# A change to a kernel

A Trainium2 kernel in raw Bass. Each change is traced through the code before it is run; then its result is given, and at the end why.

## The inputs

From the reference program:

~~~python
kernel_name = 'mk_macaron_d1_jaxref_r4_9a4957'
~~~

The reference program's inputs, by name, type and shape:

~~~text
L0_attn_x: float32 [4, 1024, 256]
L0_attn_ln_w: float32 [256]
L0_attn_ln_b: float32 [256]
L0_attn_W_in: float32 [256, 1120]
L0_attn_conv_w: float32 [4, 1, 544]
L0_attn_conv_b: float32 [544]
L0_attn_A_log: float32 [64]
L0_attn_Dp: float32 [64]
L0_attn_dt_bias: float32 [64]
L0_attn_rms_w: float32 [512]
L0_attn_W_out: float32 [512, 256]
L0_ffn_router_w: float32 [8, 256]
L0_ffn_w1: float32 [8, 256, 512]
L0_ffn_w2: float32 [8, 512, 256]
~~~

## The kernel

This version passes the check below. Parts that the changes do not touch are left out, as marked.

~~~python
import math
from contextlib import ExitStack
import concourse.bass as bass
from concourse import mybir
F32, F16, U8 = mybir.dt.float32, mybir.dt.float16, mybir.dt.uint8
U32, I32 = mybir.dt.uint32, mybir.dt.int32
ALU = mybir.AluOpType
ACT = mybir.ActivationFunctionType
AX = mybir.AxisListType
ds = bass.ds
P = 128
B, T, D = 4, 1024, 256
E, HID = 8, 512
QT = P // B
NT = B * T // P
KD, KH = D // P, HID // P
HT = NT // 2
CAP = HT * P + P
TILES = (2 * HT * P + E * (P - 1)) // P
NS = 48
WSCALE = 64.0
# ... lines 22 to 25 left out
DI, DS_, DC, NH = 512, 16, 4, 64
HP = DI // NH
NB = DI // P
C_ID, C_HALF, C_QM, C_IOTA, C_ECAP, C_TAB, C_OCT, C_TOK, C_PAD = range(9)
GT_, NG = 4, 8
HG = NG // 2
PACK, THREE = 8, 3
XIN, YB, HB = 8, 3, 3
ROW = 2 * D + 6
SPARE = TILES - 2 * HT
# ... lines 36 to 42 stand in the diff
ASCALE = 128.0
A_LOG_MAX = 88.0
LOG1P = ((0.4144192636013031, -0.962152361869812, 0.0742628201842308),
# ... lines 46 to 48 left out
C_W = [P, P, QT, E, E, NS, NS, 2 * (NT + 1), 2 * TILES]
C_OFF = [sum(C_W[:i]) for i in range(len(C_W) + 1)]
V_LNW, V_LNB, V_CW, V_CB, V_RMS, V_DTB, V_DP, V_AL = range(8)
V_W = [KD, KD, (NB + 1) * DC, NB + 1, NB, NH, NB, NH]
V_OFF = [sum(V_W[:i]) for i in range(len(V_W) + 1)]
def uses(ring, place):
# ... lines 55 to 73 stand in the diff
            return ctx.enter_context(nc.sbuf_tensor(name, shape, dt))
        def sem(name):
            return ctx.enter_context(nc.semaphore(name))
# ... lines 77 to 83 left out
        X = sb("X", [P, NT * D])
        rw = sb("rw", [P, KD * E])
        cst = sb("cst", [P, C_OFF[-1]])
        cst16 = sb("cst16", [P, 6 * P], F16)
        def const(i, n=None):
            return cst[:, C_OFF[i]:C_OFF[i] + (n or C_W[i])]
# ... lines 90 to 100 left out
        used = [0]
# ... lines 102 to 108 left out
        used[0] = 0
# ... lines 110 to 115 left out
        lg = sb("lg", [P, GT_ * E])
        mx = sb("mx", [P, GT_ * E])
        ix = sb("ix", [P, GT_ * E], U32)
        ixf = sb("ixf", [P, 2 * GT_])
        oh = sb("oh", [P, 2 * GT_ * E])
        ohb = [sb(f"ohb{p}", [P, GT_ * E], F16) for p in range(2)]
        dm = [sb(f"dm{p}", [P, GT_]) for p in range(2)]
        ed = [sb(f"ed{p}", [P, GT_]) for p in range(2)]
        den = sb("den", [P, GT_])
        rk = sb("rk", [P, GT_ * E])
        prod = sb("prod", [P, 2 * GT_ * E])
        counted = [sb(f"counted{p}", [P, E]) for p in range(2)]
        slotf = sb("slotf", [P, 2 * GT_])
        sloti = [sb(f"sloti{p}", [P, 2 * GT_], U32) for p in range(4)]
        didx = sb("didx", [P, NIDX], U32)
        place = [sb(f"place{p}", [P, 3 * NTAKE]) for p in range(2)]
        wts = sb("wts", [P, 2 * NT])
        zrow = sb("zrow", [P, ROW], F16)
        cnt = sb("cnt", [P, E])
        padi = [sb(f"padi{p}", [1, E], I32) for p in range(2)]
        nti = sb("nti", [P, E], I32)
        ntf = sb("ntf", [P, 2 * E])
        cum = sb("cum", [P, E])
        skip = sb("skip", [P, E])
        tabf = [sb(f"tabf{p}", [P, 2 * NS]) for p in range(2)]
        pairf = sb("pairf", [1, NS // THREE])
        tabi = [sb(f"tabi{p}", [1, NS // THREE], I32) for p in range(2)]
        octf = sb("octf", [1, NS + NS // PACK])
        octi = [sb(f"octi{p}", [1, NS // PACK], I32) for p in range(2)]
        used[0] = 0
# ... lines 146 to 159 stand in the diff
        yg = [sb(f"yg{p}", [P, 2 * D]) for p in range(2)]
        st = sb("st", [P, 6 * GT_])
        used[0] = 0
# ... lines 163 to 166 left out
        used[0] = experts_end
        diagD = carve(DI)
        upto = carve(QT * P, F16)
        used[0] = 0
# ... lines 171 to 187 left out
        negA = sb("negA", [P, NH])
# ... lines 189 to 198 left out
        v_ = sb("v_", [P, NH])
        vabs = sb("vabs", [P, NH])
        e_ = sb("e_", [P, NH])
        sq = sb("sq", [P, len(LOG1P) * NH])
        centre = sb("centre", [P, len(LOG1P)])
        q_ = sb("q_", [P, NH])
        a_ = sb("a_", [P, NH])
        dt_ = [sb(f"dt{p}", [P, NH]) for p in range(2)]
# ... lines 207 to 210 left out
        ma = sb("ma", [P, 6 + 2 + 2 + 2 + 2])
        mss = sb("mss", [P, 3])
        s = {}
        def S(name):
            if name not in s:
                s[name] = sem(name)
            return s[name]
        def hold(eng, name):
            eng.sem_inc(S(f"held_{name}"), 1)
        def until(routing, label):
            for at in routing:
                if at == label:
                    return
        def Xk(k):
            return X[:, ds(k * D, D)] if not isinstance(k, int) else X[:, k * D:(k + 1) * D]
        def tail(t):
            return t[:, 2 * D:ROW].bitcast(F32)
        def row(t, k, n):
            return t[:, ds(k * n, n)]
        xv = a["x"].rearrange("b (k t) d -> k b t d", t=QT)
        ov = out.rearrange("b (k t) d -> k b t d", t=QT)
        NCHUNK = E
        def sync_load(sp):
# ... lines 234 to 258 stand in the diff
            return n, w["h"][:, at:at + 512], w["l"][:, at:at + 512], stage[n % NSTAGE][:, j * 512:(j + 1) * 512]
        def split_high(act, k):
            n, hi, lo, raw = weight_part(k)
            act.wait_ge(S(f"stage_in{n % NSTAGE}"), 16 * (n // NSTAGE + 1))
            act.activation(hi, raw, ACT.Copy, scale=WSCALE).then_inc(S("high_done"), 1)
        def split_low(dve, k):
            n, hi, lo, raw = weight_part(k)
            dve.wait_ge(S("high_done"), k + 1)
            m = dve.scalar_tensor_tensor(out=lo, in0=raw, scalar=WSCALE, in1=hi, op0=ALU.mult, op1=ALU.subtract)
# ... lines 268 to 279 stand in the diff
                by_half = rwf[:, :].rearrange("p (c two e) -> p c two e", two=2, e=E)
                dve.scalar_tensor_tensor(out=by_half[:, :, 1], in0=rw[:, :].rearrange("p (c e) -> p c e", e=E), scalar=WSCALE,
                                         in1=by_half[:, :, 0], op0=ALU.mult, op1=ALU.subtract).then_inc(S("rw_low"), 1)
# ... lines 283 to 300 stand in the diff
                dve.wait_ge(S("rstd"), g0 + g + 1)
                for h in range(2):
                    q = 2 * g0 + pair(g, h)
                    for x in range(2):
                        k = g * GT_ + 2 * h + x
                        m = dve.tensor_scalar(xh[q % 4][:, x * D:(x + 1) * D], Xk(k), row(mv, k, 2)[:, 0:1], row(rstd, k, 1),
                                              ALU.subtract, ALU.mult)
                    m.then_inc(S("xh"), 1)
            def low(g):
                d = drow[g % HG].rearrange("p (j c) -> p j c", c=ROW)
                for h in range(2):
                    q = 2 * g0 + pair(g, h)
                    dve.wait_ge(S("hi"), q + 1)
                    dve.tensor_tensor(d[:, 2 * h:2 * h + 2, D:2 * D], xh[q % 4].rearrange("p (j c) -> p j c", c=D),
                                      d[:, 2 * h:2 * h + 2, 0:D], ALU.subtract).then_inc(S("lo"), 1)
            oh4 = oh[:, :].rearrange("p (j two e) -> p j two e", two=2, e=E)
# ... lines 317 to 404 stand in the diff
            stats(1)
            yield ("stats", 1)
            if r:
                dve.wait_ge(S("m_intra"), NT)
            norm(0)
            low(0)
            for g in range(NG):
                if g + 2 < NG:
                    stats(g + 2)
                    yield ("stats", g + 2)
                if g + 1 < NG:
                    norm(g + 1)
                    yield ("norm", g + 1)
                choose(g)
                yield ("choose", g)
                if g + 1 < NG:
                    low(g + 1)
                    yield ("low", g + 1)
                place_rows(g)
# ... lines 424 to 434 stand in the diff
        logit_ps, rank_ps = banks[2][:, 0:GT_ * 2 * E], banks[3][:, 0:(GT_ + 1) * E]
        def route_act(act, r):
            g0 = r * NG
            if r == 0:
                act.wait_ge(S("const_in"), 48)
                by_half = rwf[:, :].rearrange("p (c two e) -> p c two e", two=2, e=E)
                act.activation(by_half[:, :, 0], rw[:, :].rearrange("p (c e) -> p c e", e=E), ACT.Copy, scale=WSCALE)\
                    .then_inc(S("rw_high"), 1)
            def turned_rows(g):
                for h in range(2):
                    q = 2 * g0 + pair(g, h)
# ... lines 446 to 449 left out
            def rows(g):
                d = drow[g % HG].rearrange("p (j c) -> p j c", c=ROW)
                if g0 + g >= HG:
                    act.wait_ge(S(f"scat_{g % HG}"), 16 * 2 * GT_ * ((g0 + g) // HG))
# ... lines 454 to 461 left out
            def ratio(g):
                act.wait_ge(S("dm"), g0 + g + 1)
                act.activation(ed[g % 2][:, :], dm[g % 2][:, :], ACT.Exp, scale=1.0 / WSCALE).then_inc(S("ed"), 1)
# ... lines 465 to 481 left out
        def route_pe(pe, r):
            g0 = r * NG
# ... lines 484 to 486 left out
            def turned_rows(g):
                for h in range(2):
# ... lines 489 to 493 left out
                    for x in range(2):
                        for c in range(2 * KD):
                            at = (2 * h + x) * ROW + c * P
# ... lines 497 to 499 left out
            def logits(g):
                for h in range(2):
                    q = 2 * g0 + pair(g, h)
                    pe.wait_ge(S("xt"), q + 1)
                    if g0 + g:
                        pe.wait_ge(S("ohb"), g0 + g)
# ... lines 506 to 512 left out
            def ranks(g):
                pe.wait_ge(S("ohb"), g0 + g + 1)
                if g0 + g:
                    pe.wait_ge(S("slot"), g0 + g)
# ... lines 517 to 537 left out
        def route_pool(pool, r):
            g0 = r * NG
# ... lines 540 to 542 left out
            def power_of(g):
                pool.wait_ge(S("var"), g0 + g + 1)
                hold(pool, "pool")
                pool.tensor_tensor(row(rstd, g, GT_), row(var, g, GT_), row(mhalf, g, GT_), ALU.pow).then_inc(S("rstd"), 1)
            def spare(p):
                hold(pool, "pool")
                for i in range(SPARE):
                    pool.dma_start(disp[p][E * CAP + i * P:E * CAP + (i + 1) * P, :], zrow[:, :]).then_inc(S(f"spare{p}"), 16)
# ... lines 551 to 553 left out
            if r == 0:
# ... lines 555 to 558 left out
                pool.tensor_copy(tail(zrow)[:, 0:2], const(C_TOK)[:, 2 * NT:]).then_inc(S("zrow_set"), 1)
# ... lines 560 to 562 left out
            for g in range(NG):
                if g + 2 < NG:
                    power_of(g + 2)
                    yield ("power", g + 2)
                pool.wait_ge(S("slot"), g0 + g + 1)
                pool.wait_ge(S("lo"), 2 * g0 + pair(g, 1) + 1)
                pool.wait_ge(S("tok"), g0 + g + 1)
                hold(pool, "pool")
                for i in range(2 * GT_):
                    j = i // 2
                    pool.indirect_dma_start(disp[g // HG], bass.IndirectOffsetOnAxis(ap=sloti[g % HG][:, i:i + 1], axis=0),
                                            drow[g % HG][:, j * ROW:(j + 1) * ROW], None).then_inc(S(f"scat_{g % HG}"), 16)
                    yield ("sent", g, i)
        def pads(eng, q, experts):
            eng.wait_ge(S("zrow_set"), 2)
            eng.wait_ge(S("pad"), q + 1)
# ... lines 579 to 585 stand in the diff
                if t % THREE == 0:
                    words[0] = sp.value_load(tabi[q % 2][0:1, t // THREE:t // THREE + 1], min_val=0, max_val=UNITS ** THREE - 1)
                unit = words[0] >> (UNITS.bit_length() - 1) * (t % THREE)
                if t % THREE < THREE - 1:
                    unit = unit & (UNITS - 1)
                reg = sp.alloc_register(f"row_{q}_{t}")
                sp.reg_add(reg, sp.to_reg(sp.snap(unit * P)), 0)
                return sp.snap(reg, donate=True, min_val=0, max_val=E * CAP + (SPARE - 1) * P)
            for s in range(2 * TILES):
# ... lines 595 to 601 stand in the diff
                    sp.wait_ge(S("padded"), 16 * E * (q + 1))
# ... lines 603 to 608 stand in the diff
                    sp.wait_ge(S("didx"), late * NTAKES + was // NTAKE + 1)
                i = t % XIN
                sp.dma_start(xTh[i].rearrange("p (c t) -> p c t", t=P), disp[p][ds(at, P), 0:2 * D], transpose=True)\
                    .then_inc(S(f"xin_{i}"), 16)
                sp.dma_start(xtail[i], disp[p][ds(at, P), 2 * D:ROW]).then_inc(S(f"xin_{i}"), 16)
                if r and p and LATE <= t < LATE + HT:
# ... lines 615 to 624 stand in the diff
                pool.wait_ge(S("ysb"), n + 1)
                hold(pool, "pool")
                pool.indirect_dma_start(ychosen, bass.IndirectOffsetOnAxis(ap=didx[:, t % NIDX:t % NIDX + 1], axis=0),
# ... lines 628 to 637 stand in the diff
                p, t = s // TILES, s % TILES
                if t == 0:
                    pe.wait_ge(S("table"), 2 * r + p + 1)
                    pe.wait_ge(S("stage_used"), 4 * NCHUNK)
                if t % PACK == 0:
                    w = t // PACK
                    words[p, w] = pe.value_load(octi[p][0:1, w:w + 1], min_val=0, max_val=E ** PACK - 1)
                e = (words[p, t // PACK] >> (3 * (t % PACK))) & (E - 1)
                base[s] = pe.to_reg(pe.snap(e * STEP, min_val=0, max_val=(E - 1) * STEP))
            def places(s, offsets, at):
                regs = [pe.alloc_register(f"w_{r}_{s}_{at}_{o}") for o in offsets]
                for reg, o in zip(regs, offsets):
                    pe.reg_add(reg, base[s], at + o)
                return {o: pe.snap(reg, donate=True, min_val=at + o, max_val=at + o + (E - 1) * STEP,
# ... lines 652 to 682 left out
            for s in range(2 * TILES + 3):
                if s < 2 * TILES:
                    expert(s)
                if 1 <= s <= 2 * TILES:
# ... lines 687 to 689 left out
                if s - 1 in PE_AT:
                    until(routing, PE_AT[s - 1])
        def up_ps(n):
# ... lines 693 to 706 stand in the diff
                if n >= 2 and n % 2 == 0:
                    act.wait_ge(S("hq"), n // 2)
                act.activation(hr[n % 2][:, :], up_ps(n)[:, :], ACT.Relu, scale=1.0 / WSCALE).then_inc(S("hr"), 1)
# ... lines 710 to 717 left out
            def yout(s):
                n = 2 * r * TILES + s
# ... lines 720 to 723 left out
            for s in range(2 * TILES + 2):
                if s < 2 * TILES:
                    relu(s)
                if s >= 2:
# ... lines 728 to 742 stand in the diff
                    dve.wait_ge(S(f"xin_{t % XIN}"), 32 * (t // XIN + 1 + q * uses(XIN, t % XIN)))
                    if q or t >= NIDX:
                        n = (q, t - NIDX) if t >= NIDX else (q - 1, before_tile(NIDX, t))
# ... lines 746 to 761 stand in the diff
                    if n >= 2:
                        dve.wait_ge(S("hl"), n - 1)
                    dve.tensor_tensor(hq[0][:, :], hr[0][:, :], hr[0][:, :], ALU.mult).then_inc(S("hq"), 1)
                    dve.wait_ge(S("hq"), n // 2 + 1)
                else:
                    dve.wait_ge(S("hq_act"), n // 2 + 1)
                dve.wait_ge(S("hh"), n + 1)
# ... lines 769 to 775 stand in the diff
                if t % NTAKE == 1:
# ... lines 777 to 784 stand in the diff
            for p in range(YB):
                eng.wait_ge(S(f"yst_{p}"), 16 * len(range(p, (q + 1) * TILES, YB)))
# ... lines 787 to 790 left out
        def combine_sync(sp):
            all_stored(sp, 3)
            for k in range(HT, NT):
                combine_load(sp, k)
        def combine(dve, k):
            y = yl[k % NYL]
            dve.wait_ge(S(f"yl_{k % NYL}"), 16 * (k // NYL + 1))
            dve.scalar_tensor_tensor(out=Xk(k), in0=y[:, 0:D], scalar=row(wts, 2 * k, 1), in1=Xk(k),
                                     op0=ALU.mult, op1=ALU.add).then_inc(S("xhalf"), 1)
            dve.wait_ge(S("xhalf"), k + 1)
            dve.scalar_tensor_tensor(out=Xk(k), in0=y[:, D:2 * D], scalar=row(wts, 2 * k + 1, 1), in1=Xk(k),
                                     op0=ALU.mult, op1=ALU.add).then_inc(S("yl_used"), 1)
# ... lines 803 to 805 left out
        def store_rows(act, g):
            n = NT // 8
            act.wait_ge(S("yl_used"), n * (g + 1))
            for b in range(B):
                act.dma_start(out[b].rearrange("(k t) d -> t k d", t=QT)[:, g * n:(g + 1) * n, :],
                              X[b * QT:(b + 1) * QT, g * n * D:(g + 1) * n * D].rearrange("t (k d) -> t k d", d=D))\
                    .then_inc(S("stored"), 16)
# ... lines 813 to 829 left out
        def after(eng, name, count):
            if count > 0:
                eng.wait_ge(S(name), count)
# ... lines 833 to 837 left out
        v_ps = banks[0][:, 2 * P:2 * P + NH]
        sums_ps = banks[0][:, 2 * P + NH:2 * P + 3 * NH + NH // 2]
# ... lines 840 to 846 stand in the diff
                dve.memset(centre[:, n:n + 1], c)
            dve.memset(one[:, :], 1.0)
            dve.tensor_copy(rest_of_bias[:, :], vc(V_DTB)[0:1, :]).then_inc(S("m_one"), 1)
            for n in range(3):
# ... lines 851 to 854 left out
                dve.tensor_tensor(rest_of_bias[:, :], rest_of_bias[:, :], part, ALU.subtract).then_inc(S("m_one"), 1)
            dve.tensor_scalar(negA[:, :], vc(V_AL), A_LOG_MAX, None, ALU.min).then_inc(S("m_alog"), 1)
            for j in range(NB):
                dve.tensor_scalar(wo[:, j * D:(j + 1) * D], wo[:, j * D:(j + 1) * D], vc(V_RMS, j, 1), None, ALU.mult)\
                    .then_inc(S("m_wo"), 1)
            for j in range(NB):
                dve.tensor_scalar(diagD[:, j * P:(j + 1) * P], ident, vc(V_DP, j, 1), 0.5, ALU.mult, ALU.mult)\
                    .then_inc(S("m_wo"), 1)
# ... lines 863 to 877 stand in the diff
                dve.wait_ge(S("m_ra"), k + 1)
                after(dve, "m_xm", k)
                dve.tensor_scalar(xn[:, :], Xk(k), ma[:, 6:7], ma[:, 11:12], ALU.subtract, ALU.mult).then_inc(S("m_xn"), 1)
                dve.tensor_scalar(ma[:, 12:13], ma[:, 10:11], 1.0, None, ALU.add).then_inc(S("m_shift"), 1)
                dve.scalar_tensor_tensor(out=ma[:, 13:14], in0=ma[:, 6:7], scalar=-1.0, in1=ma[:, 10:11],
# ... lines 883 to 902 stand in the diff
                dve.wait_ge(S("m_Ub"), k + 1)
                for c in range(DC - 1):
                    for j in range(NB + 1):
# ... lines 906 to 908 left out
                        dve.scalar_tensor_tensor(out=o, in0=taps(p, c, QT)[:, j], scalar=vc(V_CW, j * DC + c, 1), in1=o,
                                                 op0=ALU.mult, op1=ALU.add).then_inc(S("m_tap"), 1)
            def silu(k):
                p = k % 2
                dve.wait_ge(S("m_th"), k + 1)
                dve.scalar_tensor_tensor(out=th[:, :], in0=th[:, :], scalar=1.0, in1=cv[p][:, :],
                                         op0=ALU.add, op1=ALU.mult).then_inc(S("m_si"), 1)
            def masked(k):
                n = B * DS_
                dve.wait_ge(S("m_si"), k + 1)
                dve.tensor_tensor(bm[:, :], th[0:n, NB * P:], const(C_HALF)[0:n, :], ALU.mult).then_inc(S("m_g"), 1)
                dve.tensor_tensor(cm[k % 2][0:n, :], th[n:2 * n, NB * P:], const(C_HALF)[n:2 * n, :], ALU.mult)\
                    .then_inc(S("m_g"), 1)
            def own_batch(k):
                dve.wait_ge(S("m_g"), 2 * (k + 1))
                dve.tensor_reduce(cmc[k % 2][:, :], cm[k % 2][0:B * DS_, :].rearrange("p (b t) -> p t b", b=B),
                                  mybir.AxisListType.X, ALU.add).then_inc(S("m_cmc"), 1)
            def pairs(k):
                dve.wait_ge(S("m_cbp"), k + 1)
                dve.tensor_tensor(cb[k % 2][:, :], cb_ps, const(C_QM), ALU.mult).then_inc(S("m_cb"), 1)
# ... lines 929 to 933 left out
            def gate_in(k):
                dve.wait_ge(S("m_tz"), k + 1)
                dve.scalar_tensor_tensor(out=gz[k % 2][:, :], in0=tz[:, :], scalar=1.0, in1=banks[3][:, :],
                                         op0=ALU.add, op1=ALU.mult).then_inc(S("m_gz"), 1)
# ... lines 938 to 961 left out
            def gate(k):
# ... lines 963 to 965 left out
                dve.tensor_tensor(G[:, :], yi[p][:, :], gz[p][:, :], ALU.mult).then_inc(S("m_G"), 1)
# ... lines 967 to 1001 left out
        def mamba_pool(pool, routing):
# ... lines 1003 to 1006 left out
            def deviation(k):
                pool.wait_ge(S("m_va"), k + 1)
                hold(pool, "pool")
                pool.tensor_tensor(ma[:, 10:12], ma[:, 8:10], mhalf[:, 0:2], ALU.pow).then_inc(S("m_ra"), 1)
# ... lines 1011 to 1019 left out
            def add_out(k):
                pool.wait_ge(S("m_x"), k + 1)
                pool.wait_ge(S("m_xm"), k + 1)
                pool.dma_start(Xk(k), xo[k % 2][:, :], accum_op=ALU.add).then_inc(S("m_xout"), 16)
            def add_carried(k):
                pool.wait_ge(S("m_yd"), k + 1)
                pool.wait_ge(S("m_yi"), k + 1)
                pool.dma_start(yi[k % 2][:, :], yc[:, :], accum_op=ALU.add).then_inc(S("m_car"), 16)
            def add_state(k):
                pool.wait_ge(S("m_hn"), k + 1)
                pool.wait_ge(S("m_Hd"), k + 1)
                pool.dma_start(Hs[:, :], hn[:, :], accum_op=ALU.add).then_inc(S("m_state"), 16)
            def add_turned(k):
# ... lines 1033 to 1035 left out
                pool.dma_start(yi[p][:, :], turned_y[p * P:(p + 1) * P, :], accum_op=ALU.add).then_inc(S("m_sum"), 16)
            def add_choice(k, j):
                pool.wait_ge(S("m_yg"), 2 * k + j + 1)
                after(pool, "m_xsum", 16 * (2 * k + j))
                pool.dma_start(Xk(k), yg[k % 2][:, j * D:(j + 1) * D], accum_op=ALU.add).then_inc(S("m_xsum"), 16)
# ... lines 1041 to 1090 left out
        def mamba_act(act, routing):
            act.wait_ge(S("m_in"), 16 * 6)
            act.wait_ge(S("m_alog"), 2)
            act.activation(negA[:, :], negA[:, :], ACT.Exp).then_inc(S("m_expA"), 1)
            def choices(k):
                p = k % 2
                act.wait_ge(S(f"yg_{p}"), 16 * (k // 2 + 1))
                for j in range(2):
                    act.activation(yg[p][:, j * D:(j + 1) * D], yg[p][:, j * D:(j + 1) * D], ACT.Identity,
                                   scale=row(wts, 2 * k + j, 1)).then_inc(S("m_yg"), 1)
            def sums(k):
                act.wait_ge(S("m_ep"), k + 1)
                after(act, "m_Hd", k)
                act.activation(ee[:, :], sums_ps, ACT.Exp, scale=1.0 / ASCALE).then_inc(S("m_ee"), 1)
# ... lines 1105 to 1122 left out
            def shifted(k):
                act.wait_ge(S("m_shift"), 2 * (k + 1))
                act.activation(Xk(k), Xk(k), ACT.Identity, scale=ma[:, 12:13], bias=ma[:, 13:14]).then_inc(S("m_xm"), 1)
# ... lines 1126 to 1143 left out
            def steps(k):
# ... lines 1145 to 1147 left out
                act.activation(v_[:, :], v_ps, ACT.Copy).then_inc(S("m_v"), 1)
# ... lines 1149 to 1241 left out
        def mamba_pe(pe, routing):
# ... lines 1243 to 1252 left out
            def sums(k):
# ... lines 1254 to 1258 left out
                for r in range(2):
                    rows = slice(r * B * DS_, (r + 1) * B * DS_)
# ... lines 1261 to 1267 left out
            def inter(k):
# ... lines 1269 to 1271 left out
                for r in range(2):
                    rows = slice(r * B * DS_, (r + 1) * B * DS_)
# ... lines 1274 to 1423 left out
        def _(pool):
            routing = route_pool(pool, 0)
            experts_store(pool, 0, routing)
            routing = route_pool(pool, 1)
            mamba_pool(pool, routing)
# ... lines 1429 to 1439 stand in the diff
            routing = route_pe(pe, 0)
            experts_pe(pe, 0, routing)
            routing = route_pe(pe, 1)
# ... lines 1443 to 1468 left out
def kernel(**inputs):
# ... lines 1470 to 1476 left out
    cw = g["attn_conv_w"][:, 0, channels].reshape(DC, NB + 1, P).transpose(2, 1, 0).reshape(P, -1)
    cbias = g["attn_conv_b"][channels].reshape(NB + 1, P).T
    rows = [np.broadcast_to(g[n], (P, NH)) for n in ("attn_dt_bias", "attn_A_log")]
# ... lines 1480 to 1497 left out
~~~

## The check

Each version is built for the chip and then run in the instruction-level simulator with its race detector on. The run must end, and the outputs must be finite and agree with the reference within bounds. A version can fail by a data race, a semaphore race, a deadlock, NaN or inf, wrong values, a read of memory that it has not written, or a refusal by the build. The simulator fills memory that was never written with NaN and refuses most reads of bytes that still belong to an earlier tile. The race detector takes semaphore waits and drains, with what follows from them, as order. Queue order serves between TensorE's matmuls and transposes, except in the row-tile case below; on another engine it does not order a compute instruction's write after an earlier compute instruction's read, whatever the distance. It also counts as data races, when nothing orders them, two engines on one PSUM bank and 32-partition quadrant, reads included; two matmuls from different row tiles of one tiling mode into one bank and quadrant; and two Pool instructions in which different Q7 cores both read or both write the same 16 partitions, the cores being counted from each operand's start partition. A wait on an engine's compute instruction covers its earlier compute instructions. Most reads of SBUF or PSUM bytes last written under another tensor's name are refused, padding included.

## Change 1, to the kernel above

~~~diff
--- before.py
+++ after.py
@@ -36,7 +36,8 @@
 NTAKE = 4
 NTAKES = -(-TILES // NTAKE)
 NIDX, NYL = 20, 8
-NSTAGE = 3
+NSTAGE = 8
+XTH_FREE = 2 * (NSTAGE + 3)
 ARENA, LAKE = 8984, 8952
 CLAMP = -110.0
 DOWN = 2.0 ** -20
@@ -55,19 +56,14 @@
     return len(range(place, TILES, ring))
 def before_tile(ring, t):
     return t - ring if t >= ring else max(range(t % ring, TILES, ring))
-TABLE_STEPS = 24
 UNITS = 256
 class Chain:
-    def __init__(self, eng, sem, per_tile, before=0):
-        self.eng, self.sem, self.per, self.before = eng, sem, per_tile, before
-    def at(self, tile):
-        self.base, self.n = tile * self.per + self.before * self.per, 0
+    def __init__(self, eng, sem):
+        self.eng, self.sem, self.n = eng, sem, 0
     def link(self, ins):
         self.n += 1
         ins.then_inc(self.sem, 1)
-        self.eng.wait_ge(self.sem, self.base + self.n)
-    def done(self):
-        assert self.n == self.per, (self.n, self.per)
+        self.eng.wait_ge(self.sem, self.n)
 def build(nc, a, out):
     with ExitStack() as ctx:
         def sb(name, shape, dt=F32):
@@ -146,14 +142,13 @@
         xTh = [carve(4 * P, F16) for p in range(XIN)]
         tails = carve(XIN * 3)
         xtail = [tails[:, p * 3:(p + 1) * 3].bitcast(F16) for p in range(XIN)]
-        stage_at = used[0]
         hr = [carve(HID) for p in range(2)]
         hq = [carve(HID) for p in range(2)]
         hh = [carve(HID, F16) for p in range(HB)]
         hl = [carve(HID, F16) for p in range(HB)]
         ysb = [carve(D) for p in range(YB)]
         experts_end = used[0]
-        used[0] = stage_at
+        used[0] = 0
         stage = [carve(1024) for p in range(NSTAGE)]
         used[0] = 0
         yl = [carve(2 * D, of=lake) for p in range(NYL)]
@@ -234,25 +229,26 @@
             sp.dma_start(cst[:, :], a["consts"]).then_inc(S("const_in"), 16)
             sp.dma_start(cst16[:, :], a["consts16"]).then_inc(S("const_in"), 16)
             sp.dma_start(rw[:, :], a["router"].rearrange("(c p) e -> p c e", p=P)).then_inc(S("const_in"), 16)
-            def half_of_x(p):
-                for g in range(p * HG, (p + 1) * HG):
+            def groups_of_x(first, n):
+                for g in range(first, first + n):
                     for b in range(B):
                         sp.dma_start(X[b * QT:(b + 1) * QT, g * GT_ * D:(g + 1) * GT_ * D].rearrange("t (k d) -> t k d", d=D),
                                      a["x"][b].rearrange("(k t) d -> t k d", t=QT)[:, g * GT_:(g + 1) * GT_, :])\
                             .then_inc(S(f"x_in{g}"), 16)
             views = ([a["w1"][e].rearrange("(c p) h -> p c h", p=P) for e in range(E)],
                      [a["w2"][e].rearrange("(c p) d -> p c d", p=P) for e in range(E)])
-            half_of_x(0)
+            groups_of_x(0, HG)
             n = 0
             for v in views:
                 for c in range(NCHUNK):
                     if n == NSTAGE:
-                        half_of_x(1)
+                        groups_of_x(HG, 2)
                     if n >= NSTAGE:
                         sp.wait_ge(S("stage_used"), 2 * (n - NSTAGE + 1))
                     sp.dma_start(stage[n % NSTAGE].rearrange("p (c h) -> p c h", c=v[0].shape[1]), v[c])\
                         .then_inc(S(f"stage_in{n % NSTAGE}"), 16)
                     n += 1
+            groups_of_x(HG + 2, HG - 2)
         def weight_part(k):
             n, j = k // 2, k % 2
             w, at = (w1, w2)[n // NCHUNK], (n % NCHUNK) * 1024 + j * 512
@@ -268,12 +264,8 @@
             m.then_inc(S("stage_used"), 1)
         def pair(g, h):
             return 2 * g + h
-        def route_dve(dve, r):
+        def route_dve(dve, r, chain):
             g0 = r * NG
-            cs = Chain(dve, S("stats_chain"), 2, g0)
-            cc = Chain(dve, S("choose_chain"), 9, g0)
-            cr = Chain(dve, S("rank_chain"), 4, g0)
-            cw = Chain(dve, S("weight_chain"), 2, g0)
             if r == 0:
                 dve.wait_ge(S("const_in"), 48)
                 dve.wait_ge(S("rw_high"), 1)
@@ -283,18 +275,16 @@
             def start_count():
                 dve.tensor_copy(counted[0][:, :], const(C_ECAP)).then_inc(S("counted"), 1)
             def stats(g):
-                cs.at(g)
                 if r == 0:
                     dve.wait_ge(S(f"x_in{g}"), 16 * B)
                 else:
                     dve.wait_ge(S("m_xout"), 16 * GT_ * (g + 1))
                 for j in range(GT_):
                     m = dve.bn_stats(st[:, j * 6:(j + 1) * 6], Xk(g * GT_ + j))
-                cs.link(m)
+                chain.link(m)
                 for j in range(GT_):
                     m = dve.bn_aggr(row(mv, g * GT_ + j, 2), st[:, j * 6:(j + 1) * 6])
-                cs.link(m)
-                cs.done()
+                chain.link(m)
                 v = mv[:, :].rearrange("p (k two) -> p k two", two=2)[:, g * GT_:(g + 1) * GT_, 1]
                 dve.tensor_scalar(row(var, g, GT_), v, EPS, None, ALU.add).then_inc(S("var"), 1)
             def norm(g):
@@ -317,88 +307,79 @@
             rk4 = rk[:, :].rearrange("p (j e) -> p j e", e=E)
             pr4 = prod[:, :].rearrange("p (j two e) -> p j two e", two=2, e=E)
             def choose(g):
-                cc.at(g)
                 dve.wait_ge(S("logit_ps"), 2 * g0 + pair(g, 1) + 1)
-                cc.link(dve.tensor_reduce(lg[:, :].rearrange("p (j e) -> p j e", e=E),
+                chain.link(dve.tensor_reduce(lg[:, :].rearrange("p (j e) -> p j e", e=E),
                                           logit_ps.rearrange("p (j two e) -> p j e two", two=2, e=E), AX.X, ALU.add))
                 for j in range(GT_):
                     m = dve.max(out=row(mx, j, E), in_=row(lg, j, E))
-                cc.link(m)
+                chain.link(m)
                 top = mx[:, :].rearrange("p (j e) -> p j e", e=E)
                 dve.tensor_tensor(dm[g % 2][:, :], top[:, :, 1], top[:, :, 0], ALU.subtract).then_inc(S("dm"), 1)
                 for j in range(GT_):
-                    cc.link(dve.max_index(row(ix, j, E), row(mx, j, E), row(lg, j, E)))
-                cc.link(dve.tensor_copy(ixf[:, :].rearrange("p (j two) -> p j two", two=2),
+                    chain.link(dve.max_index(row(ix, j, E), row(mx, j, E), row(lg, j, E)))
+                chain.link(dve.tensor_copy(ixf[:, :].rearrange("p (j two) -> p j two", two=2),
                                         ix[:, :].rearrange("p (j e) -> p j e", e=E)[:, :, 0:2]))
-                cc.link(dve.tensor_tensor(oh[:, :].rearrange("p (c e) -> p c e", e=E),
+                chain.link(dve.tensor_tensor(oh[:, :].rearrange("p (c e) -> p c e", e=E),
                                           const(C_IOTA).unsqueeze(1).to_broadcast([P, 2 * GT_, E]),
                                           ixf[:, :].unsqueeze(2).to_broadcast([P, 2 * GT_, E]), ALU.is_equal))
-                cc.link(dve.tensor_tensor(ohb[g % 2][:, :].rearrange("p (j e) -> p j e", e=E), oh4[:, :, 0], oh4[:, :, 1],
+                chain.link(dve.tensor_tensor(ohb[g % 2][:, :].rearrange("p (j e) -> p j e", e=E), oh4[:, :, 0], oh4[:, :, 1],
                                           ALU.add))
-                cc.done()
                 dve.sem_inc(S("ohb"), 1)
             def place_rows(g):
-                cr.at(g)
                 p, ranks = g % 2, rank_ps
                 dve.wait_ge(S("rank_ps"), g0 + g + 1)
                 dve.wait_ge(S("counted"), (2 * r + g // HG) * (HG + 1) + g % HG + 1)
-                cr.link(dve.tensor_tensor(rk4, ranks[:, 0:GT_ * E].rearrange("p (j e) -> p j e", e=E),
+                chain.link(dve.tensor_tensor(rk4, ranks[:, 0:GT_ * E].rearrange("p (j e) -> p j e", e=E),
                                           counted[p][:, :].unsqueeze(1).to_broadcast([P, GT_, E]), ALU.add))
                 dve.tensor_tensor(counted[1 - p][:, :], counted[p][:, :], ranks[:, GT_ * E:(GT_ + 1) * E], ALU.add)\
                     .then_inc(S("counted"), 1)
                 for x in range(2):
                     m = dve.tensor_tensor(pr4[:, :, x], oh4[:, :, x], rk4, ALU.mult)
-                cr.link(m)
-                cr.link(dve.tensor_reduce(slotf[:, :], prod[:, :].rearrange("p (c e) -> p c e", e=E), AX.X, ALU.add))
+                chain.link(m)
+                chain.link(dve.tensor_reduce(slotf[:, :], prod[:, :].rearrange("p (c e) -> p c e", e=E), AX.X, ALU.add))
                 if g0 + g >= HG:
                     dve.wait_ge(S(f"scat_{g % HG}"), 16 * 2 * GT_ * ((g0 + g) // HG))
                 first = drow32[g % HG].rearrange("p (j c) -> p j c", c=ROW // 2)[:, :, D + 2]
-                cr.link(dve.tensor_copy(first, ixf[:, :].rearrange("p (j two) -> p j two", two=2)[:, :, 0]))
+                chain.link(dve.tensor_copy(first, ixf[:, :].rearrange("p (j two) -> p j two", two=2)[:, :, 0]))
                 dve.tensor_copy(sloti[g % HG][:, :], slotf[:, :]).then_inc(S("slot"), 1)
-                cr.done()
             def weights_of(g):
                 p = g % 2
-                cw.at(g)
                 dve.wait_ge(S("ed"), g0 + g + 1)
                 wt = wts[:, :].rearrange("p (k two) -> p k two", two=2)[:, g * GT_:(g + 1) * GT_]
-                cw.link(dve.tensor_scalar(den[:, :], ed[p][:, :], 1.0, 2.0 * WSCALE, ALU.add, ALU.mult))
-                cw.link(dve.reciprocal(wt[:, :, 0], den[:, :]))
+                chain.link(dve.tensor_scalar(den[:, :], ed[p][:, :], 1.0, 2.0 * WSCALE, ALU.add, ALU.mult))
+                chain.link(dve.reciprocal(wt[:, :, 0], den[:, :]))
                 dve.tensor_tensor(wt[:, :, 1], wt[:, :, 0], ed[p][:, :], ALU.mult).then_inc(S("wts"), 1)
-                cw.done()
             def table(p):
                 q = 2 * r + p
                 dve.wait_ge(S("counted"), (q + 1) * (HG + 1))
-                c2 = Chain(dve, S("table_chain"), TABLE_STEPS, q)
-                c2.at(0)
-                c2.link(dve.tensor_tensor(cnt[:, :], counted[0][:, :], const(C_ECAP), ALU.subtract))
+                chain.link(dve.tensor_tensor(cnt[:, :], counted[0][:, :], const(C_ECAP), ALU.subtract))
                 dve.tensor_copy(padi[p][:, :], counted[0][0:1, :]).then_inc(S("pad"), 1)
-                c2.link(dve.tensor_scalar(ntf[:, 0:E], cnt[:, :], float(P - 1), None, ALU.add))
-                c2.link(dve.tensor_copy(nti[:, :], ntf[:, 0:E]))
-                c2.link(dve.tensor_scalar(nti[:, :], nti[:, :], int(math.log2(P)), None, ALU.arith_shift_right))
-                c2.link(dve.tensor_copy(ntf[:, 0:E], nti[:, :]))
-                c2.link(dve.tensor_copy(cum[:, 0:1], ntf[:, 0:1]))
+                chain.link(dve.tensor_scalar(ntf[:, 0:E], cnt[:, :], float(P - 1), None, ALU.add))
+                chain.link(dve.tensor_copy(nti[:, :], ntf[:, 0:E]))
+                chain.link(dve.tensor_scalar(nti[:, :], nti[:, :], int(math.log2(P)), None, ALU.arith_shift_right))
+                chain.link(dve.tensor_copy(ntf[:, 0:E], nti[:, :]))
+                chain.link(dve.tensor_copy(cum[:, 0:1], ntf[:, 0:1]))
                 for e in range(1, E):
-                    c2.link(dve.tensor_tensor(cum[:, e:e + 1], cum[:, e - 1:e], ntf[:, e:e + 1], ALU.add))
+                    chain.link(dve.tensor_tensor(cum[:, e:e + 1], cum[:, e - 1:e], ntf[:, e:e + 1], ALU.add))
                 yield ("table", p, 0)
-                c2.link(dve.tensor_scalar(skip[:, :], ntf[:, 0:E], -1.0, float(CAP // P), ALU.mult, ALU.add))
+                chain.link(dve.tensor_scalar(skip[:, :], ntf[:, 0:E], -1.0, float(CAP // P), ALU.mult, ALU.add))
                 pv = past[:, :].rearrange("o (t e) -> o t e", e=E)
-                c2.link(dve.tensor_tensor(pv, const(C_TAB).unsqueeze(2).to_broadcast([P, NS, E]),
+                chain.link(dve.tensor_tensor(pv, const(C_TAB).unsqueeze(2).to_broadcast([P, NS, E]),
                                           cum[:, :].unsqueeze(1).to_broadcast([P, NS, E]), ALU.is_ge))
-                c2.link(dve.tensor_reduce(tabf[p][:, 0:NS], pv[:, :, 0:E - 1], AX.X, ALU.add))
-                c2.link(dve.tensor_tensor(pv, pv, skip[:, :].unsqueeze(1).to_broadcast([P, NS, E]), ALU.mult))
+                chain.link(dve.tensor_reduce(tabf[p][:, 0:NS], pv[:, :, 0:E - 1], AX.X, ALU.add))
+                chain.link(dve.tensor_tensor(pv, pv, skip[:, :].unsqueeze(1).to_broadcast([P, NS, E]), ALU.mult))
                 yield ("table", p, 1)
-                c2.link(dve.tensor_reduce(tabf[p][:, NS:2 * NS], pv, AX.X, ALU.add))
-                c2.link(dve.tensor_tensor(tabf[p][:, NS:2 * NS], const(C_TAB), tabf[p][:, NS:2 * NS], ALU.add))
+                chain.link(dve.tensor_reduce(tabf[p][:, NS:2 * NS], pv, AX.X, ALU.add))
+                chain.link(dve.tensor_tensor(tabf[p][:, NS:2 * NS], const(C_TAB), tabf[p][:, NS:2 * NS], ALU.add))
                 units = tabf[p][0:1, NS:2 * NS].rearrange("o (w three) -> o w three", three=THREE)
-                c2.link(dve.scalar_tensor_tensor(out=pairf[:, :], in0=units[:, :, 2], scalar=float(UNITS), in1=units[:, :, 1],
+                chain.link(dve.scalar_tensor_tensor(out=pairf[:, :], in0=units[:, :, 2], scalar=float(UNITS), in1=units[:, :, 1],
                                                  op0=ALU.mult, op1=ALU.add))
-                c2.link(dve.scalar_tensor_tensor(out=tabi[p][:, :], in0=pairf[:, :], scalar=float(UNITS), in1=units[:, :, 0],
+                chain.link(dve.scalar_tensor_tensor(out=tabi[p][:, :], in0=pairf[:, :], scalar=float(UNITS), in1=units[:, :, 0],
                                                  op0=ALU.mult, op1=ALU.add))
-                c2.link(dve.tensor_tensor(octf[:, 0:NS], tabf[p][0:1, 0:NS], cst[0:1, C_OFF[C_OCT]:C_OFF[C_OCT] + NS], ALU.mult))
-                c2.link(dve.tensor_reduce(octf[:, NS:], octf[:, 0:NS].rearrange("o (w j) -> o w j", j=PACK), AX.X, ALU.add))
-                c2.link(dve.tensor_copy(octi[p][:, :], octf[:, NS:]))
+                chain.link(dve.tensor_tensor(octf[:, 0:NS], tabf[p][0:1, 0:NS], cst[0:1, C_OFF[C_OCT]:C_OFF[C_OCT] + NS], ALU.mult))
+                chain.link(dve.tensor_reduce(octf[:, NS:], octf[:, 0:NS].rearrange("o (w j) -> o w j", j=PACK), AX.X, ALU.add))
+                chain.link(dve.tensor_copy(octi[p][:, :], octf[:, NS:]))
                 dve.sem_inc(S("table"), 1)
-                c2.done()
                 yield ("table", p, 2)
             start_count()
             stats(0)
@@ -424,11 +405,12 @@
                 if g:
                     weights_of(g - 1)
                 yield ("place", g)
+                if g % HG == HG - 1:
+                    yield from table(g // HG)
                 if r == 0 and g < HG:
                     for k in range(g * 8, g * 8 + 8):
                         split_low(dve, k)
-                if g % HG == HG - 1:
-                    yield from table(g // HG)
+                    yield ("split", g)
                 if g == HG - 1:
                     start_count()
             weights_of(NG - 1)
@@ -579,7 +561,7 @@
             for e in experts:
                 at = eng.value_load(padi[q % 2][0:1, e:e + 1], min_val=0, max_val=(E - 1) * CAP + HT * P)
                 eng.dma_start(disp[q % 2][ds(at, P), :], zrow[:, :]).then_inc(S("padded"), 16)
-        LATE = 14
+        LATE = 18
         def experts_sync(sp, r):
             words = {}
             def first_row(q, t):
@@ -595,7 +577,8 @@
                 p, t = s // TILES, s % TILES
                 q, n = 2 * r + p, 2 * r * TILES + s
                 if t == 0:
-                    pads(sp, q, range(0, E, 2))
+                    if p == 0:
+                        pads(sp, q, range(0, E, 2))
                     sp.wait_ge(S("table"), q + 1)
                 at = first_row(q, t)
                 if t == 0:
@@ -603,6 +586,8 @@
                     sp.wait_ge(S(f"spare{p}"), 16 * SPARE)
                     for j in range(HG):
                         sp.wait_ge(S(f"scat_{j}"), 16 * 2 * GT_ * (q + 1))
+                    if n == 0:
+                        sp.wait_ge(S("stage_used"), XTH_FREE)
                 if p or t >= XIN:
                     late, was = (q, t - XIN) if t >= XIN else (q - 1, before_tile(XIN, t))
                     sp.wait_ge(S("up"), late * TILES + was + 1)
@@ -615,10 +600,10 @@
                     if t == LATE:
                         all_stored(sp, 2)
                     combine_load(sp, t - LATE)
-        POOL_AT = {t: ("sent", 5 + (t - 3) // (2 * GT_), (t - 3) % (2 * GT_)) for t in range(3, 3 + 3 * 2 * GT_)}
+        SEND_AT = {HG: 5, HG + 1: 12, HG + 2: 19, HG + 3: 25}
+        POOL_AT = {at + i: ("sent", g, i) for g, at in SEND_AT.items() for i in range(2 * GT_)}
         def experts_store(pool, r, routing):
-            until(routing, ("sent", HG, 2 * GT_ - 1))
-            until(routing, ("power", NG - 1))
+            until(routing, ("sent", HG - 1, 2 * GT_ - 1))
             for s in range(2 * TILES):
                 q, t, n = 2 * r + s // TILES, s % TILES, 2 * r * TILES + s
                 pool.wait_ge(S("didx"), q * NTAKES + t // NTAKE + 1)
@@ -628,10 +613,10 @@
                                         ysb[n % YB][:, :], None).then_inc(S(f"yst_{n % YB}"), 16)
                 if s in POOL_AT:
                     until(routing, POOL_AT[s])
-        PE_AT = {0: ("turned", 5), 2: ("logits", 5), 5: ("ranks", 5), 6: ("turned", 6), 8: ("logits", 6), 12: ("ranks", 6),
-                 13: ("turned", 7), 15: ("logits", 7), 19: ("ranks", 7)}
+        PE_AT = {3: ("ranks", 4), 5: ("turned", 5), 7: ("logits", 5), 10: ("ranks", 5), 12: ("turned", 6), 13: ("logits", 6),
+                 16: ("ranks", 6), 18: ("turned", 7), 19: ("logits", 7), 22: ("ranks", 7)}
         def experts_pe(pe, r, routing):
-            until(routing, ("ranks", HG))
+            until(routing, ("logits", HG))
             words = {}
             base = {}
             def expert(s):
@@ -693,14 +678,13 @@
             return banks[6 + n % 2]
         def down_ps(n):
             return banks[4 + n % 2][:, 0:D]
-        ACT_AT = {0: ("turned", 5), 2: ("rows", 6), 4: ("ratio", 5), 6: ("turned", 6), 9: ("rows", 7), 11: ("ratio", 6),
-                  13: ("turned", 7), 18: ("ratio", 7)}
-        PADS_AT = 24
+        ACT_AT = {1: ("rows", 5), 2: ("ratio", 4), 6: ("turned", 5), 8: ("rows", 6), 9: ("ratio", 5), 13: ("turned", 6),
+                  14: ("rows", 7), 15: ("ratio", 6), 19: ("turned", 7), 21: ("ratio", 7)}
+        PADS_AT = 27
         def experts_act(act, r, routing):
             until(routing, ("ratio", HG - 1))
             until(routing, ("turned", HG))
             pads(act, 2 * r, range(1, E, 2))
-            until(routing, ("ratio", HG))
             def relu(s):
                 n = 2 * r * TILES + s
                 act.wait_ge(S("up"), n + 1)
@@ -728,15 +712,16 @@
                     yout(s - 2)
                 if s in ACT_AT:
                     until(routing, ACT_AT[s])
-                if s == PADS_AT:
-                    pads(act, 2 * r + 1, range(1, E, 2))
-                if r and s >= TILES + LATE + 8 and (s - TILES - LATE - 8) % 5 == 0 and (s - TILES - LATE - 8) // 5 < 4:
-                    store_rows(act, (s - TILES - LATE - 8) // 5)
-        DVE_AT = {0: ("stats", 7), 1: ("norm", 6), 3: ("choose", 5), 4: ("low", 6), 5: ("place", 5), 8: ("norm", 7),
-                  10: ("choose", 6), 11: ("low", 7), 12: ("place", 6), 17: ("choose", 7), 19: ("place", 7),
-                  20: ("table", 1, 0), 21: ("table", 1, 1), 22: ("table", 1, 2), 23: None}
-        def experts_dve(dve, r, routing):
-            ct = Chain(dve, S("place"), 3)
+                if PADS_AT <= s < PADS_AT + E:
+                    pads(act, 2 * r + 1, [s - PADS_AT])
+                late = s - TILES - LATE - 5
+                if r and 0 <= late < HT and late % 4 == 0:
+                    store_rows(act, late // 4)
+        DVE_AT = {0: ("norm", 5), 1: ("choose", 4), 3: ("low", 5), 4: ("place", 4), 6: ("stats", 7), 7: ("norm", 6),
+                  8: ("choose", 5), 10: ("low", 6), 11: ("place", 5), 13: ("norm", 7), 14: ("choose", 6), 16: ("low", 7),
+                  17: ("place", 6), 20: ("choose", 7), 22: ("place", 7), 23: ("table", 1, 0), 24: ("table", 1, 1),
+                  25: ("table", 1, 2), 26: None}
+        def experts_dve(dve, r, routing, chain):
             def take(q, t0):
                 w = min(NTAKE, TILES - t0)
                 for t in range(t0, t0 + w):
@@ -746,16 +731,14 @@
                         n = n[0] * TILES + n[1]
                         dve.wait_ge(S(f"yst_{n % YB}"), 16 * (n // YB + 1))
                 b = q * NTAKES + t0 // NTAKE
-                ct.at(b)
                 x = tails.rearrange("p (s c) -> p s c", c=3)[:, t0 % XIN:t0 % XIN + w]
                 pl = place[b % 2]
                 other, at, pad = pl[:, 0:w], pl[:, NTAKE:NTAKE + w], pl[:, 2 * NTAKE:2 * NTAKE + w]
                 s = q % 2 * TILES + t0
-                ct.link(dve.tensor_tensor(other, x[:, :, 2], tabf[q % 2][:, t0:t0 + w], ALU.not_equal))
-                ct.link(dve.tensor_tensor(at, x[:, :, 0], other, ALU.add))
-                ct.link(dve.tensor_tensor(pad, x[:, :, 1], const(C_PAD)[:, s:s + w], ALU.mult))
+                chain.link(dve.tensor_tensor(other, x[:, :, 2], tabf[q % 2][:, t0:t0 + w], ALU.not_equal))
+                chain.link(dve.tensor_tensor(at, x[:, :, 0], other, ALU.add))
+                chain.link(dve.tensor_tensor(pad, x[:, :, 1], const(C_PAD)[:, s:s + w], ALU.mult))
                 dve.tensor_tensor(didx[:, t0 % NIDX:t0 % NIDX + w], at, pad, ALU.add).then_inc(S("didx"), 1)
-                ct.done()
             def low(n):
                 dve.wait_ge(S("hr"), n + 1)
                 if n % 2 == 0:
@@ -769,7 +752,7 @@
                 if n >= HB:
                     dve.wait_ge(S("down"), n - HB + 1)
                 dve.tensor_tensor(hl[n % HB][:, :], hq[n % 2][:, :], hh[n % HB][:, :], ALU.subtract).then_inc(S("hl"), 1)
-            until(routing, ("place", HG))
+            until(routing, ("split", HG - 1) if r == 0 else ("table", 0, 2))
             for s in range(2 * TILES):
                 q, t = 2 * r + s // TILES, s % TILES
                 low(2 * r * TILES + s)
@@ -777,8 +760,8 @@
                     take(q, t - 1)
                 if s in DVE_AT:
                     until(routing, DVE_AT[s])
-                if r and TILES + LATE - 4 <= s < TILES + LATE - 4 + HT:
-                    combine(dve, s - (TILES + LATE - 4))
+                if r and TILES + LATE - 2 <= s < TILES + LATE - 2 + HT:
+                    combine(dve, s - (TILES + LATE - 2))
         def chosen(k):
             return ychosen[ds(k * (2 * P), 2 * P), :].rearrange("(p j) d -> p (j d)", j=2)
         def all_stored(eng, q):
@@ -840,7 +823,7 @@
         cb_ps, bt_ps = banks[2][:, P:P + QT], banks[2][:, P + QT:P + QT + B * DS_]
         def by_heads(g):
             return R[:, :].rearrange("p (h t) -> p h t", t=QT)[:, :, g * TG:(g + 1) * TG]
-        def mamba_dve(dve, routing):
+        def mamba_dve(dve, routing, chain):
             dve.wait_ge(S("m_in"), 16 * 6)
             dve.memset(Hs[:, :], 0.0).then_inc(S("m_alog"), 1)
             for n, (_, c, _) in enumerate(LOG1P):
@@ -863,15 +846,11 @@
             dve.wait_ge(S("m_expA"), 1)
             dve.tensor_scalar(negA[:, :], negA[:, :], -1.0, None, ALU.mult).then_inc(S("m_negA"), 1)
             dve.wait_ge(S("m_negA"), 1)
-            ca = Chain(dve, S("m_chain_a"), 2)
-            cb_ = Chain(dve, S("m_chain_b"), len(LOG1P) + 3)
             def stats(k):
-                ca.at(k)
                 dve.wait_ge(S("m_xsum"), 32 * (k + 1))
-                ca.link(dve.bn_stats(ma[:, 0:6], Xk(k)))
+                chain.link(dve.bn_stats(ma[:, 0:6], Xk(k)))
                 hold(dve, "dve")
-                ca.link(dve.bn_aggr(ma[:, 6:8], ma[:, 0:6]))
-                ca.done()
+                chain.link(dve.bn_aggr(ma[:, 6:8], ma[:, 0:6]))
                 dve.tensor_scalar(ma[:, 8:9], ma[:, 7:8], EPS, None, ALU.add)
                 dve.tensor_scalar(ma[:, 9:10], ma[:, 7:8], 1.0 + EPS, EPS * EPS, ALU.mult, ALU.add).then_inc(S("m_va"), 1)
             def norm(k):
@@ -883,20 +862,18 @@
                                          op0=ALU.mult, op1=ALU.mult).then_inc(S("m_shift"), 1)
             def steps(k):
                 p = k % 2
-                cb_.at(k)
                 for n, (_, _, c) in enumerate(LOG1P):
                     dve.wait_ge(S("m_e"), len(LOG1P) * k + n + 1)
-                    cb_.link(dve.scalar_tensor_tensor(out=q_[:, :], in0=sq[:, n * NH:(n + 1) * NH], scalar=c,
+                    chain.link(dve.scalar_tensor_tensor(out=q_[:, :], in0=sq[:, n * NH:(n + 1) * NH], scalar=c,
                                                       in1=q_[:, :] if n else e_[:, :], op0=ALU.add, op1=ALU.mult))
-                cb_.link(dve.scalar_tensor_tensor(out=dt_[p][:, :], in0=v_[:, :], scalar=0.0, in1=q_[:, :], op0=ALU.max, op1=ALU.add))
-                cb_.link(dve.scalar_tensor_tensor(out=a_[:, :], in0=dt_[p][:, :], scalar=DOWN, in1=negA[:, :],
+                chain.link(dve.scalar_tensor_tensor(out=dt_[p][:, :], in0=v_[:, :], scalar=0.0, in1=q_[:, :], op0=ALU.max, op1=ALU.add))
+                chain.link(dve.scalar_tensor_tensor(out=a_[:, :], in0=dt_[p][:, :], scalar=DOWN, in1=negA[:, :],
                                                   op0=ALU.mult, op1=ALU.mult))
-                cb_.link(dve.tensor_scalar(a_[:, :], a_[:, :], CLAMP * DOWN, ASCALE / DOWN, ALU.max, ALU.mult))
+                chain.link(dve.tensor_scalar(a_[:, :], a_[:, :], CLAMP * DOWN, ASCALE / DOWN, ALU.max, ALU.mult))
                 high, rest = a16[p][:, 0:NH], a16[p][:, NH:2 * NH]
                 dve.tensor_copy(high, a_[:, :]).then_inc(S("m_a"), 1)
                 dve.wait_ge(S("m_a"), 2 * k + 1)
                 dve.tensor_tensor(rest, a_[:, :], high, ALU.subtract).then_inc(S("m_a"), 1)
-                cb_.done()
             def conv(k):
                 p = k % 2
                 dve.wait_ge(S("m_U"), k + 1)
@@ -1429,11 +1406,12 @@
             experts_store(pool, 1, routing)
         @block.vector
         def _(dve):
-            routing = route_dve(dve, 0)
-            experts_dve(dve, 0, routing)
-            routing = route_dve(dve, 1)
-            mamba_dve(dve, routing)
-            experts_dve(dve, 1, routing)
+            chain = Chain(dve, S("chain"))
+            routing = route_dve(dve, 0, chain)
+            experts_dve(dve, 0, routing, chain)
+            routing = route_dve(dve, 1, chain)
+            mamba_dve(dve, routing, chain)
+            experts_dve(dve, 1, routing, chain)
             combine_dve(dve)
         @block.tensor
         def _(pe):
~~~

### Trace

1. Hunks in order.
- NSTAGE 3→8 and `XTH_FREE` = 2·11 = 22 are set. `Chain` loses `at` and `done`.
- `stage` is carved from word 0 instead of after the tails.
- x loads are split 4+2+2 groups.
- All DVE chains become one semaphore `chain`.
- `table` moves before `split_low`, with a new yield `("split", g)`.
- LATE goes 14→18. SP pads only p = 0, and waits for XTH_FREE at n = 0.
- Pool, PE, ACT and DVE routing points move. ACT pads all experts of p = 1 at s = 27..34.
- `store_rows` and `combine` offsets move.

2. Sizes. NT = 32, HT = 16, TILES = (4096+1016)//128 = 39, SPARE = 7. `carve` itself is left out. Read as fp32 words, xTh is 8·256 = 2048, tails 24, hr 1024, hq 1024, hh 768, hl 768, ysb 768, so experts_end = 6424. Then diagD 512 and upto 2048 give 8984, exactly ARENA, which confirms the reading. Eight stages take 8192 words and fit.

3. Does `stage` overwrite live bytes? Stages 0 and 1 cover xTh, and stage 2 covers the tails (2048..2071). Their last chunks are n = 8, 9, 10. `stage_used` rises once per k, two per chunk, after `dve.wait_ge(S("high_done"), k + 1)`, so ACT's read is covered too. Value 22 means chunks 0..10 are consumed. SP waits for it at n == 0 before the first xTh DMA. Chunks 11..15 lie in stages 3..7, away from xTh and tails.

4. hr, hq, hh, hl and ysb lie under stages 2..6. hr is written after `act.wait_ge(S("up"), n + 1)`, and PE waits `stage_used` ≥ 4·8 = 32 before its first tile. The others follow hr or the matmuls. diagD is written in `mamba_dve`, long after. The loader of upto is left out, so its timing against stages 6 and 7 cannot be read.

5. Can the loader stall? Chunks 0..7 need nothing. At n = 8, groups 4 and 5 are issued before any wait. Chunk 15 waits for 16, reached by the splits of g = 0 and 1. Groups 6 and 7 follow. `stats(4)` and `stats(5)` are reached at g = 2 and 3 with their loads already issued. `stats(6)` comes in expert step 0. No cycle.

6. The shared chain: one engine increments it, trace order is program order, and each link waits for its own count. The routing generator and the expert and Mamba code interleaved with it share the same `self.n`, so counts stay exact. Moving `table` before the splits keeps `padi`'s read of counted[0] ahead of `start_count`, since later chain waits cover it.

7. Could `until` run past a label? DVE r = 0 stops at ("split", 3), then norm 5, choose 4, low 5, place 4, stats 7 and so on, which matches the generator order. At r = 1 ("table",0,2) would be missed if Mamba had already passed it. But `if r: dve.wait_ge(S("m_intra"), NT)` stands before norm(0), so little routing can have happened inside Mamba. Pool's ("sent",3,7) depends on those norms as well. PE and ACT orders agree with the old dictionaries: logits 4, ranks 4, turned 5; and turned 4, rows 5, ratio 4.

8. POOL_AT keys overlap: 12 becomes (5,0), 19 becomes (6,0), 25 and 26 become (7,0) and (7,1). Does anything vanish? `until` runs every earlier yield on the way, so (4,7), (5,7), (6,6) and (6,7) are still sent. The last is (7,7) at s = 32, before SP's scatter wait at s = 39.

9. Power 6 now runs at Pool s = 5, after ysb 6. That is yout(5) at ACT step 7. DVE wants it in norm 6 at s = 7, after low(7). relu(7) and down(5) need nothing later from DVE. It closes.

10. Power 7 is tighter. Pool reaches it at s = 12, after `ysb` ≥ 13, from yout(12) at ACT step 14, behind relu(14). DVE waits for it in norm 7 at s = 13, before low(14). Does relu(14) need DVE's hq of tile 14? Its printed wait is `hq` ≥ 7, met by low(12). The hh write is left out. If it read DVE's hq[0], ACT would have waited for `hq` n//2+1 two tiles earlier and the printed `act.wait_ge(S("hq"), n // 2)` would be redundant. That suggests hh comes from hr, and then there is no cycle. rows(7) stands after yout(12) at the same step.

11. PE side: turned 5 at tile 5 needs rows 5 (ACT 1) and low 5 (DVE 3). ACT turned 5 is at 6, PE logits 5 at 7, DVE choose 5 at 8, PE ranks 5 at 10, DVE place 5 at 11. Group 6: low 10, PE 12, ACT 13, PE 13, choose 14, ranks 16, place 17. Group 7: low 16, PE 18, ACT 19, PE 19, choose 20, ranks 22, place 22. Of PE, `low(22)` needs nothing later than up(22), which precedes ranks 7. Each producer is reachable. Bank reuse stays behind `ohb` and `slot`.

12. Pads: p = 0 has SP 4 plus ACT 4. p = 1 has ACT 8 at s = 27..34. Each q adds 128 to `padded`, matching `16 * E * (q + 1)`. `pad` for p = 1 comes at DVE s = 23. SP blocks only at s = 39, and ACT needs tile 34 at most. q = 1 pads come after tile 0 was loaded, so SP's q = 0 wait cannot be met by them.

13. Tail: SP loads combine k at s = 57+k, needing up(49+k) and the matching didx. DVE combines at s = 55+k, with up(55+k) known and the take done. The all-stored wait for q = 2 covers tiles through 38 of the round. ACT stores at s = 62, 66, 70 and 74 need yl_used 4, 8, 12, 16, given by DVE steps 58, 62, 66 and 70. LATE+HT = 34 ≤ 39. No stall.

14. Weighing: the riskiest new access is xTh and the tails over stages 0 to 2, closed by the wait for `XTH_FREE` = 22. The remaining risks are hh's source behind norm 7, which would mean a deadlock, and the unseen upto load, which would mean a race. Printed lines point away from the first and say nothing of the second. The forecast is a pass.

Verdict before the run: it passes the check (chance of passing: 72 in 100).

### Result

The version passed the check. It also gave the right result on a Trainium2 chip.

## Why change 1 passed

A near version deadlocked:

~~~text
DeadlockException: Deadlock detected!
simulate(): machine quiescent with 5 timeline(s) still parked — deadlock:
  Core 0: ACT is stuck at I-36182 (UnconditionalBranch, just after kernel.py:792): stored (Sem225) is 448 and must be >= 512. Everything found on this core that adds to it has run; ACT I-8697 (DMACopy, kernel.py:792) is the last in program order.
  Core 0: PE is stuck at I-36189 (EventSemaphore, just after kernel.py:665): barrier_Pool_Activation_PE_DVE_SP_release (Sem97) is 0 and must be >= 1. PL I-36196 (EventSemaphore) would add 4, but comes 1 instruction after I-36195, where PL is stuck.
[cut]
~~~

From that version to this one:

~~~diff
--- before.py
+++ after.py
@@ -38,5 +38,5 @@
 NIDX, NYL = 20, 8
 NSTAGE = 8
-XTH_FREE = 2 * (2 * NSTAGE - 8 + 3)
+XTH_FREE = 2 * (NSTAGE + 3)
 ARENA, LAKE = 8984, 8952
 CLAMP = -110.0
@@ -715,6 +715,7 @@
                 if PADS_AT <= s < PADS_AT + E:
                     pads(act, 2 * r + 1, [s - PADS_AT])
-                if r and s >= TILES + LATE + 8 and (s - TILES - LATE - 8) % 5 == 0 and (s - TILES - LATE - 8) // 5 < 4:
-                    store_rows(act, (s - TILES - LATE - 8) // 5)
+                late = s - TILES - LATE - 5
+                if r and 0 <= late < HT and late % 4 == 0:
+                    store_rows(act, late // 4)
         DVE_AT = {0: ("norm", 5), 1: ("choose", 4), 3: ("low", 5), 4: ("place", 4), 6: ("stats", 7), 7: ("norm", 6),
                   8: ("choose", 5), 10: ("low", 6), 11: ("place", 5), 13: ("norm", 7), 14: ("choose", 6), 16: ("low", 7),
~~~

The easiest place to break was the output stores on ACT. `LATE` rises from 14 to 18, while the ACT loop `for s in range(2 * TILES + 2)` still ends at s = 79. The old condition started at `TILES + LATE + 8` with a stride of 5. With 14 that gave s = 61, 66, 71, 76, all inside the loop. With 18 it gives 65, 70, 75, 80, so the fourth `store_rows` is never issued.

The near version kept that condition. One `store_rows` makes four DMAs of 16, or 64. The message shows `stored` at 448 against 512, exactly one group missing out of eight, with every adder already run. PE, parked at a barrier, is likely a consequence.

The passing version uses `late = s - TILES - LATE - 5` with `0 <= late < HT and late % 4 == 0`, so it stores at s = 62, 66, 70, 74. Each store finds its rows: DVE combines k at s = 55 + k, so `yl_used` reaches 4, 8, 12, 16 at 58, 62, 66, 70.

The rule comes from code and message: a wait needs its full count of issued increments. `XTH_FREE` is 22 in both versions, so that edit is inert.

The trace in hindsight. Step 13 came closest: it gives the store steps 62, 66, 70, 74 and the matching `yl_used` counts, and both recount correctly. It did not compare 74 with the ACT loop's last s = 79, nor total `stored` to 512. Its "LATE+HT = 34 ≤ 39" bounds SP's loads, not ACT's stores. The final step named xTh over the stages as riskiest, and the near run failed elsewhere.

Step 10 rested on a guess about hh's source, and step 4 on the unseen load of upto. The clean run settles both for this version in the simulator; the chip run adds a right result, not a proof of ordering.

To carry over. When a lag constant such as `LATE` grows inside a fixed-length loop, list the trip numbers of every action that depends on it. Compare the last with the loop's end, and total the increments against the final wait.
